# A change to a kernel

A Trainium2 kernel in raw Bass. Each change is traced through the code before it is run; then its result is given, and at the end why.

## The inputs

The reference program's inputs, by name, type and shape:

~~~text
x: float32 [4, 256, 128]
fside_16xSxS_0: float32 [16, 256, 256]
cond_64: float32 [4, 64]
mask_BxS_bk0: bool [4, 256]
mask_BxS_bf1: bool [4, 256]
L0_cond_g_in: float32 [128]
L0_cond_null_attn_bias: float32 [16]
L0_cond_Wq: float32 [128, 1024]
L0_cond_Wkv: float32 [128, 128]
L0_cond_Wo: float32 [1024, 128]
L0_cond_g_out: float32 [128]
L1_cond_g_norm: float32 [128]
L1_cond_Wq: float32 [128, 1024]
L1_cond_Wkv: float32 [128, 128]
L1_cond_q_scale: float32 [64]
L1_cond_k_scale: float32 [64]
L1_cond_null_attn_bias: float32 [16]
L1_cond_w0: float32 [1, 128]
L1_cond_b0: float32 [128]
L1_cond_g0: float32 [128]
L1_cond_w1: float32 [128, 128]
L1_cond_b1: float32 [128]
L1_cond_g1: float32 [128]
L1_cond_w2: float32 [128, 16]
L1_cond_b2: float32 [16]
L1_cond_Wout: float32 [1024, 128]
L1_cond_g_out: float32 [128]
L2_cond_wt: float32 [8, 128]
L2_cond_wg: float32 [8, 64]
L2_cond_w_gate: float32 [8, 128, 64]
L2_cond_w_up: float32 [8, 128, 64]
L2_cond_w_down: float32 [8, 64, 128]
L2_cond_sw_gate: float32 [128, 128]
L2_cond_sw_up: float32 [128, 128]
L2_cond_sw_down: float32 [128, 128]
L3_cond_wt: float32 [8, 128]
L3_cond_wg: float32 [8, 64]
L3_cond_w_gate: float32 [8, 128, 64]
L3_cond_w_up: float32 [8, 128, 64]
L3_cond_w_down: float32 [8, 64, 128]
L3_cond_sw_gate: float32 [128, 128]
L3_cond_sw_up: float32 [128, 128]
L3_cond_sw_down: float32 [128, 128]
~~~

## The kernel

This version passes the check below. Parts that the changes do not touch are left out, as marked.

~~~python
from contextlib import ExitStack
import numpy as np
import concourse.bass as bass
from concourse import mybir
F32 = mybir.dt.float32
F32R = mybir.dt.float32r
U8 = mybir.dt.uint8
ALU = mybir.AluOpType
ACT = mybir.ActivationFunctionType
AX = mybir.AxisListType
P = 128
B, N, D = 4, 256, 128
H, DH = 16, 64
INNER = H * DH
TILES = B * N // P
E, M, SM, G = 8, 64, 128, 64
EPS = 1e-5
FAR = 1e30
HALF_T = 512
EXPERT_TILES = E * M // P
DOWN_TILES = EXPERT_TILES + 1
CREDIT = 1
ANSWERS = 2 * B
STEPS = 16
PAIRS = H // 2
QKV = INNER + 2 * DH + H
KV = QKV - INNER
QUADS = [(0, 2 * g, 0) for g in range(4)] + [(1, 2 * g, kb) for g in range(4) for kb in range(2)]
NB_SLOTS, PROB_SLOTS, PT_SLOTS = 8, 8, 3
def layer_of(s):
    return s // B
def attention_order():
    items = []
    def put(at, kind, s, n=0):
        items.append((at, len(items), kind, s, n))
    for s in range(ANSWERS):
        base = STEPS * s
        first = 0.5 if s == 0 else 0.0
# ... lines 39 to 70 left out
        for u, (half, pair, kb) in enumerate(QUADS):
# ... lines 72 to 77 left out
        for half in range(2):
# ... lines 79 to 95 left out
    for n, at in enumerate((10, 17)):
# ... lines 97 to 111 left out
ORDER = attention_order()
QUADS_OF = {(half, pair + j): [u for u, (h, p, _) in enumerate(QUADS) if (h, p) == (half, pair)][-1]
            for half, pair, _ in QUADS for j in range(2)}
class Ring:
    def __init__(self, name, kinds, sem, banks):
        self.banks = banks
        self.full = sem(name + "_full")
        self.free = [sem(f"{name}_free{i}") for i in range(2)]
        self.at = {item: c for c, item in enumerate(it for it in ORDER if it[0] in kinds)}
    def bank(self, *item):
        return self.banks[self.at[item] % 2]
    def needs(self, *item):
        c = self.at[item]
        return self.free[c % 2], c // 2
    def filled(self, *item):
        return self.full, self.at[item] + 1
    def frees(self, *item):
        return self.free[self.at[item] % 2]
    def emptied(self, *item):
        c = self.at[item]
        return self.free[c % 2], c // 2 + 1
class Waits:
    def __init__(self, eng):
        self.eng, self.seen = eng, {}
    def wait_ge(self, which, value):
        if value > self.seen.get(which.name, 0):
            self.seen[which.name] = value
            self.eng.wait_ge(which, value)
class Chain:
    def __init__(self, eng, sem):
        self.eng, self.sem, self.base, self.n = eng, sem, 0, 0
    def __call__(self, instruction):
        instruction.then_inc(self.sem, 1)
        self.n += 1
        return instruction
    def settle(self):
        self.eng.wait_ge(self.sem, self.base + self.n)
    def enter(self, iteration, per_iteration):
        self.before, self.per = self.base + self.n, per_iteration
        self.base, self.n = self.before + iteration * per_iteration, 0
    def leave(self, iterations):
        assert self.n == self.per, (self.n, self.per)
        self.base, self.n = self.before + iterations * self.per, 0
def build(nc, a, out):
    with ExitStack() as ctx:
        _build(nc, ctx, a, out)
def _build(nc, ctx, a, out):
    def sb(name, shape, dt=F32):
        return ctx.enter_context(nc.sbuf_tensor("sb_" + name, shape, dt))
    def sem(name):
        return ctx.enter_context(nc.semaphore(name))
    bank = [ctx.enter_context(nc.psum_tensor(f"bank{i}", [P, 512], F32)) for i in range(8)]
    s_ring = Ring("s", ("S",), sem, bank[0:2])
    t_ring = Ring("t", ("xt", "kt", "qt", "T", "Z", "h", "ht", "table"), sem, bank[2:4])
    o_bank = bank[4:6]
    p_ring = Ring("p", ("kv", "q", "W", "NW"), sem, bank[6:8])
    ident = sb("ident", [P, P])
    x_sb = sb("x", [P, TILES, D])
    with ExitStack() as first:
        bias0 = first.enter_context(nc.sbuf_tensor("sb_bias0", [P, H, P], F32))
        bias1 = first.enter_context(nc.sbuf_tensor("sb_bias1", [P, H, N], F32))
    moe = Moe(sb, sem, bank, ident, x_sb)
    sb("rest_of_bias", [P, H * (P + N) - Moe.WEIGHT_WORDS])
    attention = ctx.enter_context(ExitStack())
    permanent = sb
    def sb(name, shape, dt=F32):
        return attention.enter_context(nc.sbuf_tensor("sb_" + name, shape, dt))
    with ExitStack() as early:
        stage = early.enter_context(nc.sbuf_tensor("sb_stage", [P, INNER + 2 * DH], F32))
        mask_u8 = early.enter_context(nc.sbuf_tensor("sb_mask_u8", [P, 2, B, N], U8))
# ... lines 182 to 206 left out
    out_r = sb("out_r", [P, 2])
    mlp_mv = sb("mlp_mv", [P, 2, 2])
    mlp_var = sb("mlp_var", [P, 2])
    mlp_r = sb("mlp_r", [P, 2])
    xn = sb("xn", [P, 2, D])
    xnT_hi = sb("xnT_hi", [P, N], F32R)
    xnT_lo = sb("xnT_lo", [P, N], F32R)
    kv = sb("kv", [P, 2, KV])
    sq_k = sb("sq_k", [P, 2, DH])
    ss_k = sb("ss_k", [P, 2])
    rk = sb("rk", [P, 2])
    kn = sb("kn", [P, 2, DH])
    k_src = sb("k_src", [P, 2, 2, 3 * DH], F32R)
    k_bd = sb("k_bd", [P, 2, 2, 2, N], F32R)
    v_a = sb("v_a", [P, 2, 2, 2, DH])
    sq = sb("sq", [P, INNER])
    ss = sb("ss", [P, 2, H])
    rq = sb("rq", [P, 2, H])
    qn = sb("qn", [P, 2, INNER])
    qT_hi = sb("qT_hi", [P, 2, PAIRS, N], F32R)
    qT_lo = sb("qT_lo", [P, 2, PAIRS, N], F32R)
    t0 = sb("t0", [P, 2, 2, H])
    low = sb("low", [P, 2, 2, H])
    total = sb("total", [P, 2, 2, H])
    below = sb("below", [P, 2, H])
    p_null = sb("p_null", [P, 2, H])
# ... lines 233 to 249 left out
    table = sq[0:H, 0:N + P]
    scratch = nc.dram_tensor("bias_table", [H, P, N + P], F32, kind="Internal").ap()
    recip_rows = nc.dram_tensor("recip_rows", [ANSWERS, 2, H, P], F32, kind="Internal").ap()
# ... lines 253 to 255 left out
    consts = sem("consts")
# ... lines 257 to 264 left out
    kv_high, kv_low = sem("kv_high"), sem("kv_low")
    q_squared, q_summed, rq_made, qn_made, q_high = (
        sem("q_squared"), sem("q_summed"), sem("rq_made"), sem("qn_made"), sem("q_high"))
    nb_made, masked, probs = sem("nb_made"), sem("masked"), sem("probs")
    v_done, o_even, o_odd = sem("v_done"), sem("o_even"), sem("o_odd")
# ... lines 270 to 279 left out
    def prob_of(s, i):
        half = i // PAIRS
        return prob[:, (STEPS * s + i) % PROB_SLOTS, :, 0:P * (half + 1)]
    def q_emptied(s, half, pair):
        return t_ring.emptied("qt", s, 2 * half + pair // 4) if layer_of(s) else p_ring.emptied("q", s, pair // 2)
    @block.sync
# ... lines 286 to 323 left out
    def _(eng):
        act = eng
        w = Waits(eng)
        act.dma_start(gain_in[:, 0:1], a["L0_cond_g_in"].rearrange("(d o) -> d o", o=1)).then_inc(loaded["wqkv0"], 16)
        act.dma_start(ident[:], a["ident"]).then_inc(loaded["ident"], 16)
        act.dma_start(null_key[:], a["null_key_rows"][0].partition_broadcast(P)).then_inc(loaded["null"], 16)
        act.dma_start(null_bias[:, 0], a["L0_cond_null_attn_bias"].partition_broadcast(P)).then_inc(loaded["null"], 16)
# ... lines 331 to 349 left out
        w.wait_ge(w_scaled, 1)
        act.activation(w_hi[0][:, 0:INNER + 2 * DH], stage[:], ACT.Copy).then_inc(w_high, 1)
        for kind, s, n in ORDER:
            lay, buf = layer_of(s), s % 2
            if kind == "xl":
                w.wait_ge(*t_ring.filled("xt", s, 0))
                act.activation(xnT_hi[:], t_ring.bank("xt", s, 0)[:, 0:N], ACT.Copy).then_inc(xn_high, 1)
            if kind == "kv":
                w.wait_ge(*p_ring.filled("kv", s, 0))
                act.activation(kv[:].rearrange("p t d -> p (t d)"), p_ring.bank("kv", s, 0)[:, 0:2 * KV], ACT.Copy)\
                    .then_inc(p_ring.frees("kv", s, 0), 1)
                if lay == 1:
                    w.wait_ge(*p_ring.emptied("kv", s, 0))
                    act.activation(sq_k[:], kv[:, :, 0:DH], ACT.Square).then_inc(k_squared, 1)
            if kind == "k_hi":
                w.wait_ge(*p_ring.emptied("kv", s, 0))
                act.activation(v_a[:, buf], kv[:, :, DH:2 * DH].unsqueeze(2).to_broadcast([P, 2, 2, DH]), ACT.Copy)\
                    .then_inc(kv_high, 1)
                w.wait_ge(kn_made, s + 1)
                act.activation(k_src[:, :, 0, DH:2 * DH], kn[:], ACT.Copy).then_inc(kv_high, 1)
            if kind == "ke":
                w.wait_ge(*t_ring.filled("kt", s, n))
                act.activation(k_bd[:, buf, :, :, n * P:n * P + P],
                               t_ring.bank("kt", s, n)[:].rearrange("p (a b k) -> p a b k", a=2, b=2), ACT.Copy)\
                    .then_inc(t_ring.frees("kt", s, n), 1)
            if kind == "q_square":
                w.wait_ge(*p_ring.filled("q", s, n))
                w.wait_ge(table_stored, 16)
                if n == 2:
                    w.wait_ge(q_summed, 2 * (s - B) + 1)
                act.activation(sq[:, n % 2 * 512:n % 2 * 512 + 512], p_ring.bank("q", s, n)[:], ACT.Square)\
                    .then_inc(q_squared, 1)
            if kind == "q_hi" and lay == 0:
                w.wait_ge(*p_ring.filled("q", s, n))
                act.activation(qT_hi[:, buf, 2 * n:2 * n + 2].rearrange("p j q -> p (j q)"),
                               p_ring.bank("q", s, n)[:], ACT.Copy).then_inc(q_high, 1)
            if kind == "q_hi" and lay == 1:
                w.wait_ge(*t_ring.filled("qt", s, n))
                t, c = divmod(n, 2)
                act.activation(qT_hi[:, buf, 4 * c:4 * c + 4, t * P:t * P + P],
                               t_ring.bank("qt", s, n)[:].rearrange("p (j q) -> p j q", j=4), ACT.Copy)\
                    .then_inc(q_high, 1)
            if kind == "exp":
                half, pair = divmod(n, PAIRS)
                p = prob_of(s, n)
                for j in range(2):
                    h = 2 * pair + j
                    w.wait_ge(masked, 2 * (STEPS * s + n) + j + 1)
                    act.activation(p[:, j], p[:, j], ACT.Exp, scale=-1.0, bias=low[:, buf, half, h:h + 1],
                                   accum_out=total[:, buf, half, h:h + 1]).then_inc(probs, 1)
            if kind == "T_hi":
                c = len(QUADS) * s + n
                w.wait_ge(*t_ring.filled("T", s, n))
                if c >= PT_SLOTS:
                    w.wait_ge(v_done, c - PT_SLOTS + 1)
                act.activation(pT[:, c % PT_SLOTS].rearrange("p j q -> p (j q)"), t_ring.bank("T", s, n)[:],
                               ACT.Copy).then_inc(t_ring.frees("T", s, n), 1)
            if kind == "O":
                half, g = divmod(n, 4)
                c = 8 * s + n
                u = g if half == 0 else 4 + 2 * g + 1
                w.wait_ge(v_done, len(QUADS) * s + u + 1)
                if s > 0:
                    w.wait_ge(*p_ring.filled("W", s - 1, half))
                src = o_bank[c % 2][0:DH].rearrange("p (j c q) -> p j c q", j=2, c=2)[:, :, 0]
                act.activation(oT[0:DH, half, 2 * g:2 * g + 2], src, ACT.Copy).then_inc(o_even, 1)
            if kind == "null_exp":
                w.wait_ge(below_made, 2 * s + n + 1)
                act.activation(p_null[:, n], below[:, n], ACT.Exp).then_inc(p_null_made, 1)
            if kind == "Ze":
                w.wait_ge(*t_ring.filled("Z", s, n))
                act.activation(zT[:, n], t_ring.bank("Z", s, n)[0:2 * H, 0:P], ACT.Copy)\
                    .then_inc(t_ring.frees("Z", s, n), 1)
            if kind == "We":
                w.wait_ge(*p_ring.filled("W", s, n))
                if s > 0:
                    w.wait_ge(answered, 2 * s - 1 + n)
                act.activation(ln_sb[:, n], p_ring.bank("W", s, n)[:, 0:D], ACT.Copy)\
                    .then_inc(p_ring.frees("W", s, n), 1)
            if kind == "NW":
                w.wait_ge(*p_ring.filled("NW", s, 0))
                act.activation(null_w[:, s], p_ring.bank("NW", s, 0)[0:H, 0:D], ACT.Copy)\
                    .then_inc(p_ring.frees("NW", s, 0), 1)
            if kind == "table_out":
                w.wait_ge(*t_ring.emptied("table", 0, 0))
                act.dma_start(scratch, table.unsqueeze(1).to_broadcast([H, P, N + P])).then_inc(table_stored, 16)
            if kind == "h_norm":
                w.wait_ge(mlp_dve, MLP_DVE_H[n])
# ... lines 438 to 440 left out
    def _(eng):
        pool = eng
        w = Waits(eng)
        w.wait_ge(consts, 1)
        for kind, s, n in ORDER:
            lay, b = layer_of(s), s % B
# ... lines 447 to 468 left out
            if kind == "cut":
# ... lines 470 to 477 left out
                if c >= NB_SLOTS:
                    w.wait_ge(masked, 2 * (c - NB_SLOTS) + 2)
                tile = ((bias0, bias1)[half] if lay == 0 else toep)[:, 2 * pair:2 * pair + 2]
                tile = tile[:, :, N - keys:N] if lay == 1 else tile
# ... lines 482 to 484 left out
            if kind == "scale":
                w.wait_ge(o_even, 8 * s + 4 * n + 4)
                w.wait_ge(o_odd, 8 * s + 4 * n + 4)
                w.wait_ge(recip_loaded, 32 * (2 * s + n) + 32)
                pool.tensor_tensor(oT[:, n], oT[:, n], r_rows[:], ALU.mult).then_inc(scaled, 1)
            if kind == "null":
                w.wait_ge(masked, 2 * (STEPS * s + PAIRS * n + PAIRS))
                pool.tensor_tensor(below[:, n], low[:, s % 2, n], t0[:, s % 2, n], ALU.subtract).then_inc(below_made, 1)
            if kind == "null_sum":
                w.wait_ge(p_null_made, 2 * s + n + 1)
# ... lines 495 to 505 left out
            if kind == "out":
# ... lines 507 to 509 left out
                pool.tensor_scalar(ln_sb[:, n], ln_sb[:, n], out_mv[:, n, 0:1], out_r[:, n:n + 1],
                                   ALU.subtract, ALU.mult).then_inc(pool_step, 1)
                w.wait_ge(pool_step, 2 * c + 1)
                pool.tensor_tensor(ln_sb[:, n], ln_sb[:, n], gain_out[:, lay], ALU.mult).then_inc(pool_step, 1)
# ... lines 514 to 519 left out
            if kind == "w1" and n == 2:
# ... lines 521 to 523 left out
                pool.tensor_tensor(stage[:, 0:INNER].rearrange("p (h d) -> p h d", d=DH),
                                   stage[:, 0:INNER].rearrange("p (h d) -> p h d", d=DH),
                                   null_k[:, 1].unsqueeze(1).to_broadcast([P, H, DH]), ALU.mult)\
                    .then_inc(null_product, 1)
            if kind == "w1" and n == 0:
                w.wait_ge(null_sum, 1)
                pool.tensor_tensor(null_s[:, 1:2], null_s[:, 0:1], minus_half[:, 0:1], ALU.pow).then_inc(null_rs, 1)
        moe.gpsimd(pool)
    @block.vector
    def _(eng):
        dve = eng
        w = Waits(eng)
        chain = Chain(dve, dve_step)
        def weight_null(layer):
            w.wait_ge(null_product, layer + 1)
            product = (prob[:, 0:2].rearrange("p a b (h d) -> p (a b h) d", d=DH) if layer == 0 else
                       stage[:, 0:INNER].rearrange("p (h d) -> p h d", d=DH))
            chain(dve.tensor_reduce(w_null[:], product, AX.X, ALU.add))
            chain.settle()
            chain(dve.tensor_copy(w_hi[layer][:, QKV - H:], w_null[:]))
            chain.settle()
            dve.tensor_tensor(w_lo[layer][:, QKV - H:], w_null[:], w_hi[layer][:, QKV - H:].bitcast(F32), ALU.subtract)\
                .then_inc(w_made, 1)
        dve.memset(minus_half[:], -0.5).then_inc(consts, 1)
        dve.memset(k_src[:].bitcast(F32), 0.0).then_inc(consts, 1)
        w.wait_ge(loaded["null"], 16 * 3)
        dve.tensor_scalar(null_k[:, 0], null_key[:], -0.125, None, ALU.mult).then_inc(null_k_made, 1)
        for kind, s, n in ORDER:
            lay, b, buf = layer_of(s), s % B, s % 2
            if kind == "stats":
                w.wait_ge(loaded["x"], 16)
                if lay == 1:
                    w.wait_ge(answered, 2 * (s - B) + 2)
                for t in range(2):
                    chain(dve.bn_stats(stats[:, t], x_sb[:, 2 * b + t]))
                chain.settle()
                for t in range(2):
# ... lines 561 to 566 left out
            if kind == "norm":
                w.wait_ge(rstd_made, s + 1)
                for t in range(2):
                    dve.tensor_scalar(xn[:, t], x_sb[:, 2 * b + t], mv[:, t, 0:1], rstd[:, t:t + 1],
                                      ALU.subtract, ALU.mult).then_inc(xn_made, 1)
            if kind == "xl":
                w.wait_ge(xn_high, s + 1)
                dve.tensor_tensor(xnT_lo[:], t_ring.bank("xt", s, 0)[:, 0:N], xnT_hi[:].bitcast(F32), ALU.subtract)\
                    .then_inc(t_ring.frees("xt", s, 0), 1)
                if s == 0:
                    w.wait_ge(w_high, 1)
                    dve.tensor_tensor(w_lo[0][:, 0:INNER + 2 * DH], stage[:],
                                      w_hi[0][:, 0:INNER + 2 * DH].bitcast(F32), ALU.subtract).then_inc(w_low, 1)
                    weight_null(0)
                    w.wait_ge(loaded["masks"], 32)
# ... lines 582 to 584 left out
            if kind == "k_norm":
                w.wait_ge(*p_ring.emptied("kv", s, 0))
                if lay == 0:
                    dve.tensor_scalar(kn[:], kv[:, :, 0:DH], -0.125, None, ALU.mult).then_inc(kn_made, 1)
                    dve.tensor_tensor(t0[:, buf], kv[:, :, 2 * DH:],
                                      null_bias[:, 0].unsqueeze(1).to_broadcast([P, 2, H]), ALU.subtract)\
                        .then_inc(dve_step, 1)
                    chain.n += 1
                else:
                    w.wait_ge(k_squared, s - B + 1)
                    chain(dve.tensor_reduce(ss_k[:], sq_k[:], AX.X, ALU.add))
                    chain.settle()
                    dve.tensor_scalar(ss_k[:], ss_k[:], 1e-24, None, ALU.max).then_inc(k_summed, 1)
            if kind == "k_hi" and lay == 1:
                w.wait_ge(rk_made, s - B + 1)
                for t in range(2):
                    ins = dve.scalar_tensor_tensor(kn[:, t], kv[:, t, 0:DH], rk[:, t:t + 1], k_gain[:],
                                                   ALU.mult, ALU.mult)
                ins.then_inc(kn_made, 1)
            if kind == "k_lo":
                w.wait_ge(kv_high, 2 * s + 2)
                dve.tensor_tensor(k_src[:, :, 1, DH:2 * DH], kn[:], k_src[:, :, 0, DH:2 * DH].bitcast(F32),
                                  ALU.subtract).then_inc(kv_low, 1)
            if kind == "q_lo" and lay == 0:
                w.wait_ge(q_high, 4 * s + n + 1)
                dve.tensor_tensor(qT_lo[:, buf, 2 * n:2 * n + 2].rearrange("p j q -> p (j q)"),
                                  p_ring.bank("q", s, n)[:],
                                  qT_hi[:, buf, 2 * n:2 * n + 2].rearrange("p j q -> p (j q)").bitcast(F32),
                                  ALU.subtract).then_inc(p_ring.frees("q", s, n), 1)
            if kind == "q_lo" and lay == 1:
                w.wait_ge(q_high, 4 * s + n + 1)
                t, c = divmod(n, 2)
                dve.tensor_tensor(qT_lo[:, buf, 4 * c:4 * c + 4, t * P:t * P + P],
                                  t_ring.bank("qt", s, n)[:].rearrange("p (j q) -> p j q", j=4),
                                  qT_hi[:, buf, 4 * c:4 * c + 4, t * P:t * P + P].bitcast(F32),
                                  ALU.subtract).then_inc(t_ring.frees("qt", s, n), 1)
            if kind == "q_sums":
                w.wait_ge(q_squared, 4 * (s - B) + 2 * n + 2)
# ... lines 623 to 625 left out
            if kind == "q_norm":
                w.wait_ge(rq_made, 2 * (s - B) + n + 1)
                for c in range(2):
                    r = rq[:, n, 8 * c:8 * c + 8].unsqueeze(2).to_broadcast([P, 8, DH])
                    dve.tensor_tensor(qn[:, n, c * 512:c * 512 + 512].rearrange("p (h d) -> p h d", d=DH),
                                      p_ring.bank("q", s, 2 * n + c)[:].rearrange("p (h d) -> p h d", d=DH), r,
                                      ALU.mult).then_inc(p_ring.frees("q", s, 2 * n + c), 1)
                chain(dve.tensor_tensor(t0[:, buf, n], kv[:, n, 2 * DH:], rq[:, n], ALU.mult))
                chain.settle()
                chain(dve.tensor_tensor(t0[:, buf, n], t0[:, buf, n], null_bias[:, 1], ALU.subtract))
            if kind == "min":
                half, pair = divmod(n, PAIRS)
                c = STEPS * s + n
                keys = P * (half + 1)
                p = prob_of(s, n)
                if pair == 0:
                    chain.settle()
                if c >= PROB_SLOTS:
                    of, i = divmod(c - PROB_SLOTS, STEPS)
                    w.wait_ge(*t_ring.filled("T", of, QUADS_OF[divmod(i, PAIRS)]))
                w.wait_ge(nb_made, c + 1)
                w.wait_ge(*s_ring.filled("S", s, n))
                for j in range(2):
                    h = 2 * pair + j
                    ins = dve.tensor_tensor_reduce(p[:, j], s_ring.bank("S", s, n)[:, j * keys:j * keys + keys],
                                                   nb[:, c % NB_SLOTS, j, 0:keys], 1.0, t0[:, buf, half, h:h + 1],
                                                   ALU.add, ALU.min, low[:, buf, half, h:h + 1])
                    ins.then_inc(masked, 1)
            if kind == "O":
                half, g = divmod(n, 4)
                c = 8 * s + n
                u = g if half == 0 else 4 + 2 * g + 1
                w.wait_ge(v_done, len(QUADS) * s + u + 1)
                if s > 0:
                    w.wait_ge(*p_ring.filled("W", s - 1, half))
                src = o_bank[c % 2][DH:P].rearrange("p (j c q) -> p j c q", j=2, c=2)[:, :, 1]
                dve.tensor_copy(oT[DH:P, half, 2 * g:2 * g + 2], src).then_inc(o_odd, 1)
            if kind == "null_recip":
                w.wait_ge(total_made, 2 * s + n + 1)
                dve.reciprocal(shares[:, n, 1], total[:, buf, n]).then_inc(recip_made, 1)
            if kind == "W_stats":
                w.wait_ge(*p_ring.emptied("W", s, n))
                dve.bn_stats(out_st[:], ln_sb[:, n]).then_inc(out_stats_made, 1)
            if kind == "W_aggr":
                w.wait_ge(out_stats_made, 2 * s + n + 1)
                dve.bn_aggr(out_mv[:, n], out_st[:]).then_inc(out_mv_made, 1)
            if kind == "h":
                w.wait_ge(loaded["mlp"], 16 * 9)
                w.wait_ge(*t_ring.filled("h", 0, n))
                flat_h = mh.rearrange("p n d -> p (n d)")
                src = t_ring.bank("h", 0, n)[:, 0:2 * D]
                if n == 0:
                    dve.tensor_copy(flat_h, src).then_inc(t_ring.frees("h", 0, n), 1)
                else:
                    dve.tensor_tensor(mh, src.rearrange("p (n d) -> p n d", d=D),
                                      mlp_rows[:, 2].unsqueeze(1).to_broadcast([P, 2, D]), ALU.add)\
                        .then_inc(t_ring.frees("h", 0, n), 1)
                w.wait_ge(*t_ring.emptied("h", 0, n))
# ... lines 684 to 689 left out
            if kind == "h_norm":
                w.wait_ge(mlp_pool, n + 1)
                for c in range(2):
                    chain(dve.tensor_scalar(mh[:, c], mh[:, c], mlp_mv[:, c, 0:1], mlp_r[:, c:c + 1],
                                            ALU.subtract, ALU.mult))
                chain.settle()
                dve.tensor_tensor(mh, mh, mlp_rows[:, n].unsqueeze(1).to_broadcast([P, 2, D]), ALU.mult)\
                    .then_inc(mlp_dve, 1)
            if kind == "h_silu":
                w.wait_ge(mlp_act, n + 1)
                chain(dve.tensor_scalar(me, me, 1.0, None, ALU.add))
                chain.settle()
                chain(dve.reciprocal(me, me))
                chain.settle()
                dve.tensor_tensor(mh, mh, me, ALU.mult).then_inc(mlp_dve, 1)
            if kind == "ht":
                w.wait_ge(*t_ring.filled("ht", 0, n))
                dve.tensor_copy(mhT, t_ring.bank("ht", 0, n)[:, 0:N]).then_inc(t_ring.frees("ht", 0, n), 1)
            if kind == "table":
                dve.memset(table[:, N:], -FAR).then_inc(consts, 1)
                w.wait_ge(*t_ring.filled("table", 0, 0))
                w.wait_ge(consts, 3)
                dve.tensor_scalar(table[:, 0:N], t_ring.bank("table", 0, 0)[0:H, 0:N], b2, None, ALU.add)\
                    .then_inc(t_ring.frees("table", 0, 0), 1)
            if kind == "w1":
                body = slice(0, INNER + 2 * DH)
                if n == 0:
                    w.wait_ge(loaded["gains"], 16 * 5)
                    w.wait_ge(loaded["wqkv1"], 32)
                    chain(dve.tensor_scalar(stage[:], stage[:], gain_in[:, 1:2], None, ALU.mult))
                    chain(dve.tensor_tensor(k_gain[:], qk_scale[:, 0], qk_scale[:, 1], ALU.mult))
                    chain(dve.tensor_tensor(null_k[:, 1], null_key[:], null_key[:], ALU.mult))
                    chain.settle()
                    chain(dve.tensor_scalar(k_gain[:], k_gain[:], -8.0, None, ALU.mult))
# ... lines 724 to 739 left out
    def _(eng):
        pe = eng
        w = Waits(eng)
        w.wait_ge(loaded["ident"], 16)
        for kind, s, n in ORDER:
            lay, buf = layer_of(s), s % 2
# ... lines 746 to 753 left out
            if kind == "xt":
                w.wait_ge(xn_made, 2 * s + 2)
                for t in range(2):
                    ins = pe.transpose(dst[:, t * P:t * P + P], xn[:, t], ident[:])
                ins.then_inc(full, 1)
            if kind == "kv":
                w.wait_ge(*t_ring.emptied("xt", s, 0))
                w.wait_ge(w_made, lay + 1)
                w.wait_ge(w_low, lay + 1)
                for t in range(2):
                    for i, (lhs, rhs) in enumerate(((xnT_hi, w_hi), (xnT_hi, w_lo), (xnT_lo, w_hi))):
                        ins = pe.matmul(dst[:, t * KV:t * KV + KV], lhs[:, t * P:t * P + P], rhs[lay][:, INNER:],
                                        start=(i == 0), stop=(i == 2))
                ins.then_inc(full, 1)
            if kind == "q" and lay == 0:
                w.wait_ge(*t_ring.emptied("xt", s, 0))
                w.wait_ge(w_low, 1)
                for j in range(2):
                    cols = slice((2 * n + j) * P, (2 * n + j) * P + P)
                    for i, (lhs, rhs) in enumerate(((w_hi, xnT_hi), (w_hi, xnT_lo), (w_lo, xnT_hi))):
                        ins = pe.matmul(dst[:, j * N:j * N + N], lhs[0][:, cols], rhs[:], start=(i == 0), stop=(i == 2))
                ins.then_inc(full, 1)
            if kind == "q" and lay == 1:
                t, c = divmod(n, 2)
                for i, (lhs, rhs) in enumerate(((xnT_hi, w_hi), (xnT_hi, w_lo), (xnT_lo, w_hi))):
                    ins = pe.matmul(dst[:], lhs[:, t * P:t * P + P], rhs[1][:, c * 512:c * 512 + 512],
                                    start=(i == 0), stop=(i == 2))
                ins.then_inc(full, 1)
            if kind == "qt":
                t, c = divmod(n, 2)
                w.wait_ge(*p_ring.emptied("q", s, n))
                for j in range(4):
                    ins = pe.transpose(dst[:, j * P:j * P + P], qn[:, t, (4 * c + j) * P:(4 * c + j) * P + P], ident[:])
                ins.then_inc(full, 1)
            if kind == "kt":
                w.wait_ge(kv_low, s + 1)
                for part in range(2):
                    for blk, first in enumerate((DH, 0)):
                        at = (2 * part + blk) * P
                        ins = pe.transpose(dst[:, at:at + P], k_src[:, n, part, first:first + P].bitcast(F32), ident[:])
                ins.then_inc(full, 1)
            if kind == "S":
                half, pair = divmod(n, PAIRS)
                c = STEPS * s + n
                if c >= 2:
                    w.wait_ge(masked, 2 * c - 2)
                w.wait_ge(*t_ring.emptied("kt", s, half))
                w.wait_ge(*q_emptied(s, half, pair))
                keys = P * (half + 1)
                dst = s_ring.bank("S", s, n)[:, 0:2 * keys]
                for i, (lhs, part) in enumerate(((qT_hi, 0), (qT_hi, 1), (qT_lo, 0))):
                    ins = pe.matmul(dst, lhs[:, buf, pair, half * P:half * P + P], k_bd[:, buf, part, :, 0:keys],
                                    start=(i == 0), stop=(i == 2))
                ins.then_inc(s_ring.full, 1)
            if kind == "T":
                half, pair, kb = QUADS[n]
                w.wait_ge(probs, 2 * (STEPS * s + PAIRS * half + pair + 2))
                for j in range(4):
                    p = prob_of(s, PAIRS * half + pair + j // 2)
                    ins = pe.transpose(dst[:, j * P:j * P + P], p[:, j % 2, kb * P:kb * P + P], ident[:])
                ins.then_inc(full, 1)
            if kind == "V":
                half, pair, kb = QUADS[n]
                c = len(QUADS) * s + n
                quad = 8 * s + 4 * half + pair // 2
                w.wait_ge(*t_ring.emptied("T", s, n))
                w.wait_ge(kv_high, 2 * s + 2)
                if kb == 0 and quad >= 2:
                    w.wait_ge(o_even, quad - 1)
                    w.wait_ge(o_odd, quad - 1)
                ins = pe.matmul(o_bank[quad % 2][:], v_a[:, buf, kb].rearrange("p c d -> p (c d)"),
                                pT[:, c % PT_SLOTS].rearrange("p j q -> p (j q)"), start=(kb == 0), stop=(kb == half))
                ins.then_inc(v_done, 1)
            if kind == "Z":
                w.wait_ge(shares_made, 2 * s + n + 1)
                pe.transpose(dst[0:2 * H, 0:P], shares[:, n].rearrange("p c h -> p (c h)"), ident[:]).then_inc(full, 1)
            if kind == "W":
                w.wait_ge(loaded["wo"], 16 * 3)
                w.wait_ge(scaled, 2 * s + n + 1)
                w.wait_ge(*p_ring.emptied("NW", lay, 0))
                for j in range(PAIRS):
                    pe.matmul(dst[:, 0:D], oT[:, n, j], wo[lay][:, j], start=(j == 0), stop=False)
                pe.matmul(dst[:, 0:D], zT[0:H, n], null_w[:, lay], start=False, stop=True).then_inc(full, 1)
            if kind == "NW":
                w.wait_ge(loaded["wo"], 16 * 3)
                for j in range(PAIRS):
                    ins = pe.matmul(dst[0:H, 0:D], null_cols[:, j], wo[s][:, j], start=(j == 0), stop=(j == PAIRS - 1))
                ins.then_inc(full, 1)
            if kind == "h":
                w.wait_ge(loaded["mlp"], 16 * 9)
                for c in range(2):
                    lhs, rhs = (pos_rows[:, c * P:c * P + P], w0b0) if n == 0 else (mhT[:, c * P:c * P + P], w1)
                    if n == 1:
                        w.wait_ge(*t_ring.emptied("ht", 0, 0))
                    ins = pe.matmul(dst[:, c * D:c * D + D], lhs, rhs, start=True, stop=True)
                ins.then_inc(full, 1)
            if kind == "ht":
                w.wait_ge(mlp_dve, MLP_DVE_SILU[n])
                for c in range(2):
                    ins = pe.transpose(dst[:, c * P:c * P + P], mh[:, c], ident[:])
                ins.then_inc(full, 1)
            if kind == "table":
                w.wait_ge(*t_ring.emptied("ht", 0, 1))
                pe.matmul(dst[0:H, 0:N], w2, mhT, start=True, stop=True).then_inc(full, 1)
        w.wait_ge(answered, 2 * ANSWERS)
        moe.tensor(pe)
MLP_DVE_VAR, MLP_DVE_H, MLP_DVE_SILU = (1, 4), (2, 5), (3, 6)
class Moe:
    WEIGHT_WORDS = 2 * (2 * DOWN_TILES * P + DOWN_TILES * D + 2 * E) + B + B * P + EXPERT_TILES * P + E * E
    def __init__(self, sb, sem, bank, ident, x_sb):
        self.bank, self.ident, self.x_sb = bank, ident, x_sb
        self.w_raw = [sb(f"moe_w{i}", [P, 2, DOWN_TILES, P]) for i in range(2)]
# ... lines 866 to 874 left out
        self.consts = sem("moe_consts")
# ... lines 876 to 899 left out
    def load(self, sp, a):
        def dma(dst, src):
            sp.dma_start(dst, src).then_inc(self.loaded, 16)
        for i, name in ((0, "L2_cond_"), (1, "L3_cond_")):
            for n, which in enumerate(("gate", "up")):
# ... lines 905 to 917 left out
    N_LOADS = 12 + 4 + 3
    def scalar(self, act):
        bank = self.bank
        for layer in range(2):
            if layer == 0:
                for c in range(2):
                    act.wait_ge(self.x_turned, c + 1)
                    act.activation(self.xT_hi[:, c * 512:c * 512 + 512], bank[c][:], ACT.Copy).then_inc(self.x_hi, 1)
            else:
                act.wait_ge(self.added, 2 + CREDIT)
                act.activation(self.xT_hi[:], self.xT[:], ACT.Copy).then_inc(self.x_hi, 2)
            if layer == 0:
                act.wait_ge(self.loaded, 16 * self.N_LOADS)
                act.activation(self.w_hi[0][:], self.w_raw[0][:], ACT.Copy).then_inc(self.w_hi_done, 1)
            act.wait_ge(self.shifted, layer + 1)
            act.activation(self.score[:], self.score[:], ACT.Exp, scale=0.5).then_inc(self.exps, 1)
            if layer == 0:
                act.activation(self.w_hi[1][:], self.w_raw[1][:], ACT.Copy).then_inc(self.w_hi_done, 1)
            with act.Fori(2 * layer, 2 * layer + 2) as v:
                for m in range(DOWN_TILES):
# ... lines 938 to 940 left out
        for c in range(2):
            act.wait_ge(self.out_turned, c + 1)
            act.activation(self.leak[:, c], bank[c][:], ACT.Copy).then_inc(self.out_ready, 1)
    def prepare(self, dve, chain):
        dve.wait_ge(self.loaded, 16 * self.N_LOADS)
        dve.tensor_copy(self.g_rep[:], self.gT[:].unsqueeze(2).to_broadcast([G, B, P])).then_inc(self.consts, 1)
        dve.tensor_copy(self.sel[:], self.sel_raw[:]).then_inc(self.consts, 1)
    def vector(self, dve, chain):
        bank, score, red = self.bank, self.score, self.red
        def over(x):
            return x.unsqueeze(2).to_broadcast([P, TILES, E])
        def weights_low(layer):
            dve.wait_ge(self.w_hi_done, layer + 1)
            dve.tensor_tensor(self.w_lo[layer][:], self.w_raw[layer][:], self.w_hi[layer][:].bitcast(F32),
                              ALU.subtract).then_inc(self.w_ready, 1)
        for layer in range(2):
            if layer == 0:
# ... lines 958 to 972 left out
            chain.settle()
            dve.tensor_tensor(score[:], lg, over(red[:]), ALU.subtract).then_inc(self.shifted, 1)
            dve.wait_ge(self.exps, layer + 1)
            chain(dve.tensor_reduce(red[:], score[:], AX.X, ALU.add))
# ... lines 977 to 1034 left out
    def gpsimd(self, pool):
        pass
    def tensor(self, pe):
        bank, ident = self.bank, self.ident
        for layer in range(2):
            if layer == 0:
# ... lines 1041 to 1044 left out
                pe.wait_ge(self.x_copied, 2)
                pe.wait_ge(self.consts, 2)
            else:
                pe.wait_ge(self.added, 2 + CREDIT)
# ... lines 1049 to 1062 left out
            with pe.Fori(2 * layer, 2 * layer + 2) as v:
                cols = bass.ds((v - 2 * layer) * HALF_T, HALF_T)
                def down(m):
                    pe.wait_ge(self.hidden, v * DOWN_TILES + m + 1 + CREDIT)
                    if m == 0:
                        pe.wait_ge(self.added, v + CREDIT)
                    return pe.matmul(bank[0][:], self.w_down[layer][:, m], self.hid[:, m], start=(m == 0),
                                     stop=(m == DOWN_TILES - 1))
                for m in range(DOWN_TILES):
                    pe.wait_ge(self.hidden, v * DOWN_TILES + max(m - 1, 0) + CREDIT)
                    for n, (base, ready) in enumerate(((4, self.gate), (6, self.up))):
# ... lines 1074 to 1076 left out
                        pe.matmul(dst, w_hi, self.xT_lo[:, cols], start=False, stop=False)
                        pe.matmul(dst, w_lo, self.xT_hi[:, cols], start=False, stop=True).then_inc(ready, 1)
                    if m < EXPERT_TILES:
                        pe.matmul(bank[2 + m % 2][:], self.sel[:, m], self.wT[:, cols], start=True, stop=True)\
# ... lines 1081 to 1089 left out
    def store(self, sp, out, stored):
        for c in range(2):
            sp.wait_ge(self.out_ready, c + 1)
            sp.dma_start(out.rearrange("(c t p) d -> c p t d", p=P, t=4)[c],
                         self.leak[:, c].rearrange("p (t d) -> p t d", d=D)).then_inc(stored, 16)
        sp.wait_ge(stored, 32)
# ... lines 1096 to 1112 left out
def kernel(**inputs):
# ... lines 1114 to 1143 left out
    aps = {n: nc.dram_tensor("in_" + n, v.shape, mybir.dt.from_np(v.dtype), kind="ExternalInput").ap()
           for n, v in arrays.items()}
    out = nc.dram_tensor("out", (B * N, D), F32, kind="ExternalOutput").ap()
# ... lines 1147 to 1150 left out
~~~

## The check

Each version is built for the chip and then run in the instruction-level simulator with its race detector on. The run must end, and the outputs must be finite and agree with the reference within bounds. A version can fail by a data race, a semaphore race, a deadlock, NaN or inf, wrong values, a read of memory that it has not written, or a refusal by the build. The simulator fills memory that was never written with NaN and refuses most reads of bytes that still belong to an earlier tile.

## Change 1, to the kernel above

~~~diff
--- before.py
+++ after.py
@@ -161,9 +161,9 @@
     def sem(name):
         return ctx.enter_context(nc.semaphore(name))
     bank = [ctx.enter_context(nc.psum_tensor(f"bank{i}", [P, 512], F32)) for i in range(8)]
-    s_ring = Ring("s", ("S",), sem, bank[0:2])
-    t_ring = Ring("t", ("xt", "kt", "qt", "T", "Z", "h", "ht", "table"), sem, bank[2:4])
-    o_bank = bank[4:6]
+    s_banks, s_done = bank[0:3], sem("s_done")
+    t_ring = Ring("t", ("xt", "kt", "qt", "T", "Z", "h", "ht", "table"), sem, bank[3:5])
+    o_bank = bank[5]
     p_ring = Ring("p", ("kv", "q", "W", "NW"), sem, bank[6:8])
     ident = sb("ident", [P, P])
     x_sb = sb("x", [P, TILES, D])
@@ -216,8 +216,8 @@
     ss_k = sb("ss_k", [P, 2])
     rk = sb("rk", [P, 2])
     kn = sb("kn", [P, 2, DH])
-    k_src = sb("k_src", [P, 2, 2, 3 * DH], F32R)
-    k_bd = sb("k_bd", [P, 2, 2, 2, N], F32R)
+    k_src = sb("k_src", [P, 2, 2, 2, DH], F32R)
+    kT = sb("kT", [P, 2, 2, N], F32R)
     v_a = sb("v_a", [P, 2, 2, 2, DH])
     sq = sb("sq", [P, INNER])
     ss = sb("ss", [P, 2, H])
@@ -366,11 +366,12 @@
                 act.activation(v_a[:, buf], kv[:, :, DH:2 * DH].unsqueeze(2).to_broadcast([P, 2, 2, DH]), ACT.Copy)\
                     .then_inc(kv_high, 1)
                 w.wait_ge(kn_made, s + 1)
-                act.activation(k_src[:, :, 0, DH:2 * DH], kn[:], ACT.Copy).then_inc(kv_high, 1)
+                act.activation(k_src[:, :, 0], kn[:].unsqueeze(2).to_broadcast([P, 2, 2, DH]), ACT.Copy)\
+                    .then_inc(kv_high, 1)
             if kind == "ke":
                 w.wait_ge(*t_ring.filled("kt", s, n))
-                act.activation(k_bd[:, buf, :, :, n * P:n * P + P],
-                               t_ring.bank("kt", s, n)[:].rearrange("p (a b k) -> p a b k", a=2, b=2), ACT.Copy)\
+                act.activation(kT[:, buf, :, n * P:n * P + P],
+                               t_ring.bank("kt", s, n)[:, 0:2 * P].rearrange("p (a k) -> p a k", a=2), ACT.Copy)\
                     .then_inc(t_ring.frees("kt", s, n), 1)
             if kind == "q_square":
                 w.wait_ge(*p_ring.filled("q", s, n))
@@ -411,7 +412,7 @@
                 w.wait_ge(v_done, len(QUADS) * s + u + 1)
                 if s > 0:
                     w.wait_ge(*p_ring.filled("W", s - 1, half))
-                src = o_bank[c % 2][0:DH].rearrange("p (j c q) -> p j c q", j=2, c=2)[:, :, 0]
+                src = o_bank[0:DH].rearrange("p (j c q) -> p j c q", j=2, c=2)[:, :, 0]
                 act.activation(oT[0:DH, half, 2 * g:2 * g + 2], src, ACT.Copy).then_inc(o_even, 1)
             if kind == "null_exp":
                 w.wait_ge(below_made, 2 * s + n + 1)
@@ -545,7 +546,6 @@
             dve.tensor_tensor(w_lo[layer][:, QKV - H:], w_null[:], w_hi[layer][:, QKV - H:].bitcast(F32), ALU.subtract)\
                 .then_inc(w_made, 1)
         dve.memset(minus_half[:], -0.5).then_inc(consts, 1)
-        dve.memset(k_src[:].bitcast(F32), 0.0).then_inc(consts, 1)
         w.wait_ge(loaded["null"], 16 * 3)
         dve.tensor_scalar(null_k[:, 0], null_key[:], -0.125, None, ALU.mult).then_inc(null_k_made, 1)
         for kind, s, n in ORDER:
@@ -603,8 +603,8 @@
                 ins.then_inc(kn_made, 1)
             if kind == "k_lo":
                 w.wait_ge(kv_high, 2 * s + 2)
-                dve.tensor_tensor(k_src[:, :, 1, DH:2 * DH], kn[:], k_src[:, :, 0, DH:2 * DH].bitcast(F32),
-                                  ALU.subtract).then_inc(kv_low, 1)
+                dve.tensor_tensor(k_src[:, :, 1], kn[:].unsqueeze(2).to_broadcast([P, 2, 2, DH]),
+                                  k_src[:, :, 0].bitcast(F32), ALU.subtract).then_inc(kv_low, 1)
             if kind == "q_lo" and lay == 0:
                 w.wait_ge(q_high, 4 * s + n + 1)
                 dve.tensor_tensor(qT_lo[:, buf, 2 * n:2 * n + 2].rearrange("p j q -> p (j q)"),
@@ -644,10 +644,10 @@
                     of, i = divmod(c - PROB_SLOTS, STEPS)
                     w.wait_ge(*t_ring.filled("T", of, QUADS_OF[divmod(i, PAIRS)]))
                 w.wait_ge(nb_made, c + 1)
-                w.wait_ge(*s_ring.filled("S", s, n))
+                w.wait_ge(s_done, c + 1)
                 for j in range(2):
                     h = 2 * pair + j
-                    ins = dve.tensor_tensor_reduce(p[:, j], s_ring.bank("S", s, n)[:, j * keys:j * keys + keys],
+                    ins = dve.tensor_tensor_reduce(p[:, j], s_banks[(2 * c + j) % 3][:, 0:keys],
                                                    nb[:, c % NB_SLOTS, j, 0:keys], 1.0, t0[:, buf, half, h:h + 1],
                                                    ALU.add, ALU.min, low[:, buf, half, h:h + 1])
                     ins.then_inc(masked, 1)
@@ -658,7 +658,7 @@
                 w.wait_ge(v_done, len(QUADS) * s + u + 1)
                 if s > 0:
                     w.wait_ge(*p_ring.filled("W", s - 1, half))
-                src = o_bank[c % 2][DH:P].rearrange("p (j c q) -> p j c q", j=2, c=2)[:, :, 1]
+                src = o_bank[DH:P].rearrange("p (j c q) -> p j c q", j=2, c=2)[:, :, 1]
                 dve.tensor_copy(oT[DH:P, half, 2 * g:2 * g + 2], src).then_inc(o_odd, 1)
             if kind == "null_recip":
                 w.wait_ge(total_made, 2 * s + n + 1)
@@ -708,7 +708,7 @@
             if kind == "table":
                 dve.memset(table[:, N:], -FAR).then_inc(consts, 1)
                 w.wait_ge(*t_ring.filled("table", 0, 0))
-                w.wait_ge(consts, 3)
+                w.wait_ge(consts, 2)
                 dve.tensor_scalar(table[:, 0:N], t_ring.bank("table", 0, 0)[0:H, 0:N], b2, None, ALU.add)\
                     .then_inc(t_ring.frees("table", 0, 0), 1)
             if kind == "w1":
@@ -788,23 +788,23 @@
             if kind == "kt":
                 w.wait_ge(kv_low, s + 1)
                 for part in range(2):
-                    for blk, first in enumerate((DH, 0)):
-                        at = (2 * part + blk) * P
-                        ins = pe.transpose(dst[:, at:at + P], k_src[:, n, part, first:first + P].bitcast(F32), ident[:])
+                    ins = pe.transpose(dst[:, part * P:part * P + P],
+                                       k_src[:, n, part].rearrange("p c d -> p (c d)").bitcast(F32), ident[:])
                 ins.then_inc(full, 1)
             if kind == "S":
                 half, pair = divmod(n, PAIRS)
                 c = STEPS * s + n
-                if c >= 2:
-                    w.wait_ge(masked, 2 * c - 2)
+                if c >= 1:
+                    w.wait_ge(masked, 2 * c - 1)
                 w.wait_ge(*t_ring.emptied("kt", s, half))
                 w.wait_ge(*q_emptied(s, half, pair))
                 keys = P * (half + 1)
-                dst = s_ring.bank("S", s, n)[:, 0:2 * keys]
                 for i, (lhs, part) in enumerate(((qT_hi, 0), (qT_hi, 1), (qT_lo, 0))):
-                    ins = pe.matmul(dst, lhs[:, buf, pair, half * P:half * P + P], k_bd[:, buf, part, :, 0:keys],
-                                    start=(i == 0), stop=(i == 2))
-                ins.then_inc(s_ring.full, 1)
+                    for j in range(2):
+                        rows = slice(j * DH, j * DH + DH)
+                        ins = pe.matmul(s_banks[(2 * c + j) % 3][:, 0:keys], lhs[rows, buf, pair, half * P:half * P + P],
+                                        kT[rows, buf, part, 0:keys], start=(i == 0), stop=(i == 2))
+                ins.then_inc(s_done, 1)
             if kind == "T":
                 half, pair, kb = QUADS[n]
                 w.wait_ge(probs, 2 * (STEPS * s + PAIRS * half + pair + 2))
@@ -818,10 +818,10 @@
                 quad = 8 * s + 4 * half + pair // 2
                 w.wait_ge(*t_ring.emptied("T", s, n))
                 w.wait_ge(kv_high, 2 * s + 2)
-                if kb == 0 and quad >= 2:
-                    w.wait_ge(o_even, quad - 1)
-                    w.wait_ge(o_odd, quad - 1)
-                ins = pe.matmul(o_bank[quad % 2][:], v_a[:, buf, kb].rearrange("p c d -> p (c d)"),
+                if kb == 0 and quad >= 1:
+                    w.wait_ge(o_even, quad)
+                    w.wait_ge(o_odd, quad)
+                ins = pe.matmul(o_bank[:], v_a[:, buf, kb].rearrange("p c d -> p (c d)"),
                                 pT[:, c % PT_SLOTS].rearrange("p j q -> p (j q)"), start=(kb == 0), stop=(kb == half))
                 ins.then_inc(v_done, 1)
             if kind == "Z":
~~~

### Trace

1. Hunks in order.
   - Banks: `s_ring` on bank[0:2] becomes `s_banks = bank[0:3]` with the semaphore `s_done`; `t_ring` moves to bank[3:5]; `o_bank` becomes the single bank 5.
   - SBUF: `k_src` becomes [P,2,2,2,64]; `k_bd` gives way to `kT` [P,2,2,256].
   - ScalarE: `k_hi` writes two copies of `kn`; `ke` fills `kT`; `O` reads `o_bank`.
   - VectorE: the `k_src` memset and its `consts` increment go; `k_lo` writes two copies; `min` waits on `s_done` and reads `s_banks[(2c+j)%3]`; `O` reads `o_bank`; the table waits for `consts` 2.
   - TensorE: `kt` does two transposes; `S` does six K=64 matmuls over two banks and waits `masked` 2c-1; `V` waits `o_even`/`o_odd` for `quad`.

2. Bank total: 3 + 2 + 1 + 2 = 8, with `p_ring` still on 6 and 7, so no two groups share a bank. `Moe` uses all eight, but `pe` waits `answered, 2 * ANSWERS` first. The last answers depend on `scaled`, which needs every `o_even`/`o_odd`, so bank 5 is idle. They also depend on the row totals, hence on all `probs` and `masked`, so banks 0 to 2 are idle as well.

3. Is `k_src` fully written without the memset? `k_src[:, :, 0]` is [P,2,2,64], filled from `kn[:].unsqueeze(2)` broadcast to the same shape. `k_src[:, :, 1]` has that shape too and is filled by `k_lo`. Together these are all 2*2*2*64 = 512 words. `kt` waits `kv_low, s + 1`, and `k_lo` itself waited `kv_high, 2 * s + 2`, the count after the part 0 write. Both tile indices t and both parts are written before the first transpose. The broadcast has three free dimensions, as `v_a`'s does.

4. Do the values agree? `k_src[:, n, part]` flattened is [128 tokens, (copy, d)]. Its transpose has kn^T on rows 0-63 and again on rows 64-127. The old `first = DH` gave [kn, 0], that is kn on rows 0-63 only, for head 2*pair. The old `first = 0` gave [0, kn], rows 64-127, for head 2*pair+1. New j=0 contracts rows 0-63 of `qT`, new j=1 rows 64-127: the same products with the zeros dropped. `ke` copies columns 0:256 as (part, key) into `kT[:, buf, :, n*128:n*128+128]`, and the two transposes write exactly those 256 columns. For half 0, keys = 128 needs only tile n=0; for half 1 the wait on `kt` n=1 comes first, and ring emptying of n=0 belongs to the half 0 steps earlier on this queue.

5. Legality of the K=64 matmuls. Both operands begin at partition 0 or 64 and match each other, so each takes its own row position. Output is [128, keys], at most 256 fp32 = 1 KiB, inside a bank. `kT` is F32R and is produced by ScalarE as F32R, as `qT_hi` is; the DVE writes `qT_lo`. No operand mismatch appears.

6. Different row tiles may run concurrently and must not write one bank together (the Trainium skill, PSUM page). c=0: j=0 to bank 0, j=1 to bank 1. c=1: banks 2 and 0. c=2: banks 1 and 2. c=127 (last): 254%3=2, 255%3=0. Within one c the two banks always differ. Across c, bank (2c)%3 passes from row tile 0 at c to row tile 64 at c+1. At c+1 the PE waits `masked, 2(c+1)-1 = 2c+1`, which counts the read of index 2c, itself after `s_done` c+1. That separates the two tiles.

7. Is the reuse count right? Step c writes indices 2c and 2c+1, whose banks last held 2c-3 and 2c-2. The later one's read brings `masked` to 2c-1. c=1: wait 1, bank 0's index 0 read. c=2: wait 3, index 2 (bank 2) read, and index 1 (bank 1) before it. c=127: wait 253, index 252. Meanwhile the DVE may still read index 2c-1 in bank (2c+2)%3, which step c does not touch, so no bank conflict.

8. `s_done` rises on the last matmul (i=2, j=1). Does it cover j=0, i=2 in the other row tile? The Trainium skill's TensorE page states that matmuls of concurrent tiles complete in program order and that one increment on the last is sound. Each bank's group has its own `start` at i=0, and interleaving in different banks clears nothing of the other, since the zero region is one bank.

9. Single `o_bank`. `V` with kb==0 waits both counts at `quad`. O item c=8s+n raises each to c+1, so `quad` means O(quad-1) is done: quad 1 waits 1, quad 9 waits 9, quad 63 waits 63. The kb=1 matmul accumulates before O, which waits for the later V through `u = 4 + 2*g + 1`. ScalarE reads partitions 0-63 and VectorE 64-127, different quadrants. Overwriting is closed.

10. Can the tighter waits deadlock? All engines walk `ORDER`. V(q) now needs O(q-1) instead of O(q-2), and O for s>0 needs W(s-1, half). S(c) now needs the first half of min(c-1) instead of all of min(c-2). If each lies earlier in `ORDER`, no cycle exists. `attention_order` is left out, so the positions cannot be confirmed. A quad covers two score steps, which leaves O a place between V's, and min(c-1) depends only on S(c-1), its `nb`, and a T of at least eight steps back. No printed line shows a cycle; this stays the main open risk.

11. `consts`: the increments printed are `minus_half` and the table memset, 2 in total, and the table waits 2 after its own memset. Pool's wait for 1 is met by `minus_half`, as needed by the `pow`. Any other waiter is in lines left out.

12. `kT` reuse: ScalarE writes buffer s%2 after `kt` of s is filled. Matmuls and transposes run in program order on the PE, so scores of s-2 placed earlier have read it; this is the ordering `k_bd` had. `k_src` rewriting keeps its waits. SBUF shrinks by 1 + 4 KiB, so space cannot run out. Later tensors move down; what overlays `stage` and `mask_u8` sits in lines left out.

13. Weighing. No printed line gives a race or a wrong value. The riskiest new access is S(c+1) at row tile 64 writing the bank that row tile 0 filled and the DVE read, closed by `w.wait_ge(masked, 2 * c - 1)`. The remaining doubt is a deadlock from the shorter slack in `V` and `S`, dependent on the unseen order. The forecast is a pass.

Verdict before the run: it passes the check (chance of passing: 77 in 100).

### Result

The version passed the check. It also gave the right result on a Trainium2 chip.

## Why change 1 passed

A near version failed with a data race:

~~~text
PsumBankConflict: PSUM bank conflict (core 0): PE WRITE(bank0) and the earlier PE WRITE(bank0) both use PSUM bank 0, partitions 0-31, and nothing orders them: the earlier instruction is PE instruction #41 and engine PE is only synchronized with PE instructions through #34. PSUM collision: two Tensor Engine matmuls from different row tiles (stationary operands at SBUF partitions 0 and 64, tiling mode 64x128) write the same PSUM bank quadrant (partitions 0-127 and 0-127) without ordering. The PE array runs different row tiles of one tiling mode concurrently; on trn2 this is NRT error 1004 (PSUM_COLLISION) at 4 or more fp32 columns per matmul and silently wrong sums at 1-2 columns.
[cut]
~~~

From that version to this one:

~~~diff
--- before.py
+++ after.py
@@ -709,5 +709,5 @@
                 dve.memset(table[:, N:], -FAR).then_inc(consts, 1)
                 w.wait_ge(*t_ring.filled("table", 0, 0))
-                w.wait_ge(consts, 3)
+                w.wait_ge(consts, 2)
                 dve.tensor_scalar(table[:, 0:N], t_ring.bank("table", 0, 0)[0:H, 0:N], b2, None, ALU.add)\
                     .then_inc(t_ring.frees("table", 0, 0), 1)
@@ -795,5 +795,5 @@
                 half, pair = divmod(n, PAIRS)
                 c = STEPS * s + n
-                if c >= 2:
+                if c >= 1:
                     w.wait_ge(masked, 2 * c - 1)
                 w.wait_ge(*t_ring.emptied("kt", s, half))
~~~

The scores could most easily break where a PSUM bank passes from one row tile to the other. `s_banks[(2 * c + j) % 3]` sends c=0, j=0 to bank 0 from rows 0-63, and c=1, j=1 (index 3) to bank 0 from rows 64-127. The PSUM skill page says different row tiles must not write one bank at the same time.

The line that orders them is `w.wait_ge(masked, 2 * c - 1)` under `if c >= 1:`. At c=1 it waits for `masked` 1, the read of index 0, which itself follows `s_done` 1. For later c it covers index 2c-2, the latest earlier use of either bank that step c writes.

The near version had the same wait value but the guard `if c >= 2:`, so c=1 ran without it. Its message reports two PE writes to bank 0, stationary operands at partitions 0 and 64, with nothing ordering them. The pair is likely the c=0 and c=1 scores; the message gives #41 but no source line.

The near version also kept `w.wait_ge(consts, 3)`, although only two printed increments of `consts` remain, so it would likely have hung later (not run).

Within one c the two tiles use different banks. One increment on the last matmul suffices because matmuls complete in program order (TensorE skill page).

The trace in hindsight. The forecast was right. Steps 6 and 7 decided it: they find the handover of a bank between row tiles, and step 7 runs the critical trip, "c=1: wait 1, bank 0's index 0 read". Step 11 counts `consts` correctly at 2.

Step 10 is false in "a T of at least eight steps back". min(c) waits for the T of the quad that holds step c-8. For even c that quad also holds c-7, so the T needs `probs` of a step only seven back.

Step 10's freedom from deadlock and step 12's reuse of `kT` rest on the left-out `attention_order`. The pass settles both for this order, as it does the unseen `consts` waiters and the SBUF overlays.

To carry over. When full-height matmuls are split into row tiles that rotate over PSUM banks, list which row tile writes each bank from the first trips on, and check that the guard on the reuse wait starts at the first trip that reuses a bank.
